# Attention phases re-pipelined: program-ordered TensorE, staged projection steps, later value matmuls, and causal masks added by half-height bf16 matmuls

A Trainium2 kernel in Tile, reviewed for correctness before it was run.

## The reference

~~~python
import numpy as np
import jax
import jax.numpy as jnp
def _softmax(x, axis=-1):
    return jax.nn.softmax(x, axis=axis)
def _gelu(x):
    return jax.nn.gelu(x, approximate=True)
def _silu(x):
    return jax.nn.silu(x)
def _sigmoid(x):
    return jax.nn.sigmoid(x)
def _layernorm(x, axis=-1, eps=1e-05):
    m = jnp.mean(x, axis=axis, keepdims=True)
    v = jnp.var(x, axis=axis, keepdims=True)
    return (x - m) / jnp.sqrt(v + eps)
def _scatter_add(tgt, idx, src, axis=0):
    return tgt.at[idx].add(src)
def _segment_sum(src, seg, n):
    return jax.ops.segment_sum(src, seg, n)
kernel_name = 'mk_hybrid_d1_jaxref_r8_52f1ac'
def setup_inputs(seed: int=0):
    np.random.seed(seed)
    _w = jnp.asarray
    def _L0_attn_a_setup():
        import jax, jax.numpy as jnp
        import numpy as np
        NUM_HEADS = 16
        NUM_KV_HEADS = 4
        ROPE_BASE = 10000.0
        def _rotate_half(x):
            x1 = x[..., ::2]
            x2 = x[..., 1::2]
            return jnp.stack((-x2, x1), axis=-1).reshape(x.shape)
        def apply_rope(x, positions, base):
            head_dim = x.shape[-1]
            inv_freq = 1.0 / base ** (jnp.arange(0, head_dim, 2, dtype=jnp.float32) / head_dim)
            freqs = positions.astype(jnp.float32)[:, None] * inv_freq[None, :]
            cos = jnp.repeat(jnp.cos(freqs), 2, axis=-1)[None, :, None, :]
            sin = jnp.repeat(jnp.sin(freqs), 2, axis=-1)[None, :, None, :]
            return x * cos + _rotate_half(x) * sin
        key = jax.random.key(seed)
        ks = jax.random.split(key, 9)
        B, S, H = (2, 256, 256)
        kvdim = NUM_KV_HEADS * (H // NUM_HEADS)
        s = 0.02
        return {'x': jax.random.normal(ks[0], (B, S, H), jnp.float32), 'Wq': jax.random.normal(ks[1], (H, H), jnp.float32) * s, 'bq': jnp.zeros((H,), jnp.float32), 'Wk': jax.random.normal(ks[2], (kvdim, H), jnp.float32) * s, 'bk': jnp.zeros((kvdim,), jnp.float32), 'Wv': jax.random.normal(ks[3], (kvdim, H), jnp.float32) * s, 'bv': jnp.zeros((kvdim,), jnp.float32), 'Wo': jax.random.normal(ks[4], (H, H), jnp.float32) * s, 'bo': jnp.zeros((H,), jnp.float32)}
    _L0_attn_a_in = _L0_attn_a_setup()
    def _L0_attn_b_setup():
        import jax, jax.numpy as jnp
        import numpy as np
        N_HEADS = 16
        key = jax.random.key(seed)
        ks = jax.random.split(key, 5)
        D = 256
        x = jax.random.normal(ks[0], (2, 256, D), dtype=jnp.float32)
        scale = 1.0 / np.sqrt(D)
        Wq = jax.random.normal(ks[1], (D, D), dtype=jnp.float32) * scale
        Wk = jax.random.normal(ks[2], (D, D), dtype=jnp.float32) * scale
        Wv = jax.random.normal(ks[3], (D, D), dtype=jnp.float32) * scale
        Wo = jax.random.normal(ks[4], (D, D), dtype=jnp.float32) * scale
        return {'x': x, 'Wq': Wq, 'Wk': Wk, 'Wv': Wv, 'Wo': Wo}
    _L0_attn_b_in = _L0_attn_b_setup()
    def _L0_ffn_setup():
        import jax, jax.numpy as jnp
        import numpy as np
        BLOCK_SIZE = 32
        HIDDEN_SIZE = 256
        MLP_DIM = 2048
        NVFP4_LUT = jnp.array([0.0, 0.5, 1.0, 1.5, 2.0, 3.0, 4.0, 6.0, 0.0, -0.5, -1.0, -1.5, -2.0, -3.0, -4.0, -6.0], dtype=jnp.float32)
        def dequant_nvfp4(W_packed, scales, block=BLOCK_SIZE):
            N = W_packed.shape[0]
            low = W_packed & 15
            high = W_packed >> 4 & 15
            idx = jnp.stack([low, high], axis=-1).reshape(N, -1)
            vals = NVFP4_LUT[idx]
            K = vals.shape[1]
            vals = vals.reshape(N, K // block, block) * scales[:, :, None]
            return vals.reshape(N, K)
        key = jax.random.key(seed)
        ks = jax.random.split(key, 7)
        x = jax.random.normal(ks[0], (4, 32, HIDDEN_SIZE), dtype=jnp.float32)
        gate_W_packed = jax.random.randint(ks[1], (MLP_DIM, HIDDEN_SIZE // 2), 0, 32, dtype=jnp.int32)
        gate_scales = jax.random.uniform(ks[2], (MLP_DIM, HIDDEN_SIZE // BLOCK_SIZE), dtype=jnp.float32) * 0.1 + 0.001
        up_W_packed = jax.random.randint(ks[3], (MLP_DIM, HIDDEN_SIZE // 2), 0, 32, dtype=jnp.int32)
        up_scales = jax.random.uniform(ks[4], (MLP_DIM, HIDDEN_SIZE // BLOCK_SIZE), dtype=jnp.float32) * 0.1 + 0.001
        down_W_packed = jax.random.randint(ks[5], (HIDDEN_SIZE, MLP_DIM // 2), 0, 32, dtype=jnp.int32)
        down_scales = jax.random.uniform(ks[6], (HIDDEN_SIZE, MLP_DIM // BLOCK_SIZE), dtype=jnp.float32) * 0.1 + 0.001
        return {'x': x, 'gate_W_packed': gate_W_packed, 'gate_scales': gate_scales, 'up_W_packed': up_W_packed, 'up_scales': up_scales, 'down_W_packed': down_W_packed, 'down_scales': down_scales}
    _L0_ffn_in = _L0_ffn_setup()
    _d = {'L0_attn_a_x': _L0_attn_a_in['x'], 'L0_attn_a_Wq': _L0_attn_a_in['Wq'], 'L0_attn_a_bq': _L0_attn_a_in['bq'], 'L0_attn_a_Wk': _L0_attn_a_in['Wk'], 'L0_attn_a_bk': _L0_attn_a_in['bk'], 'L0_attn_a_Wv': _L0_attn_a_in['Wv'], 'L0_attn_a_bv': _L0_attn_a_in['bv'], 'L0_attn_a_Wo': _L0_attn_a_in['Wo'], 'L0_attn_a_bo': _L0_attn_a_in['bo'], 'L0_attn_b_Wq': _L0_attn_b_in['Wq'], 'L0_attn_b_Wk': _L0_attn_b_in['Wk'], 'L0_attn_b_Wv': _L0_attn_b_in['Wv'], 'L0_attn_b_Wo': _L0_attn_b_in['Wo'], 'L0_ffn_gate_W_packed': _L0_ffn_in['gate_W_packed'], 'L0_ffn_gate_scales': _L0_ffn_in['gate_scales'], 'L0_ffn_up_W_packed': _L0_ffn_in['up_W_packed'], 'L0_ffn_up_scales': _L0_ffn_in['up_scales'], 'L0_ffn_down_W_packed': _L0_ffn_in['down_W_packed'], 'L0_ffn_down_scales': _L0_ffn_in['down_scales']}
    _x0 = _d['L0_attn_a_x']
    _d['L0_attn_a_x'] = jax.random.normal(jax.random.fold_in(jax.random.key(seed), 1), (1, 2048, 256), dtype=_x0.dtype)
    del _x0
    return _d
def reference(L0_attn_a_x, L0_attn_a_Wq, L0_attn_a_bq, L0_attn_a_Wk, L0_attn_a_bk, L0_attn_a_Wv, L0_attn_a_bv, L0_attn_a_Wo, L0_attn_a_bo, L0_attn_b_Wq, L0_attn_b_Wk, L0_attn_b_Wv, L0_attn_b_Wo, L0_ffn_gate_W_packed, L0_ffn_gate_scales, L0_ffn_up_W_packed, L0_ffn_up_scales, L0_ffn_down_W_packed, L0_ffn_down_scales):
    def _L0_attn_a_ref(x, Wq, bq, Wk, bk, Wv, bv, Wo, bo):
        import jax, jax.numpy as jnp
        import numpy as np
        NUM_HEADS = 16
        NUM_KV_HEADS = 4
        ROPE_BASE = 10000.0
        def _rotate_half(x):
            x1 = x[..., ::2]
            x2 = x[..., 1::2]
            return jnp.stack((-x2, x1), axis=-1).reshape(x.shape)
        def apply_rope(x, positions, base):
            head_dim = x.shape[-1]
            inv_freq = 1.0 / base ** (jnp.arange(0, head_dim, 2, dtype=jnp.float32) / head_dim)
            freqs = positions.astype(jnp.float32)[:, None] * inv_freq[None, :]
            cos = jnp.repeat(jnp.cos(freqs), 2, axis=-1)[None, :, None, :]
            sin = jnp.repeat(jnp.sin(freqs), 2, axis=-1)[None, :, None, :]
            return x * cos + _rotate_half(x) * sin
        B, S, hidden = x.shape
        head_dim = hidden // NUM_HEADS
        scale = head_dim ** (-0.5)
        rep = NUM_HEADS // NUM_KV_HEADS
        positions = jnp.arange(S)
        q = (x @ Wq.T + bq).reshape(B, S, NUM_HEADS, head_dim)
        k = (x @ Wk.T + bk).reshape(B, S, NUM_KV_HEADS, head_dim)
        v = (x @ Wv.T + bv).reshape(B, S, NUM_KV_HEADS, head_dim)
        q = apply_rope(q, positions, ROPE_BASE)
        k = apply_rope(k, positions, ROPE_BASE)
        k = jnp.repeat(k, rep, axis=2)
        v = jnp.repeat(v, rep, axis=2)
        scores = jnp.einsum('bthd,bshd->bhts', q, k) * scale
        causal = jnp.tril(jnp.ones((S, S), dtype=bool))
        scores = jnp.where(causal[None, None, :, :], scores, -jnp.inf)
        probs = jax.nn.softmax(scores, axis=-1)
        attended = jnp.einsum('bhts,bshd->bthd', probs, v).reshape(B, S, hidden)
        return attended @ Wo.T + bo
    def _L0_attn_b_ref(x, Wq, Wk, Wv, Wo):
        import jax, jax.numpy as jnp
        import numpy as np
        N_HEADS = 16
        B, S, D = x.shape
        H = N_HEADS
        hd = D // H
        def split_heads(t):
            return t.reshape(B, S, H, hd).transpose(0, 2, 1, 3)
        q = split_heads(x @ Wq.T)
        k = split_heads(x @ Wk.T)
        v = split_heads(x @ Wv.T)
        scores = jnp.einsum('bhqd,bhkd->bhqk', q, k) / jnp.sqrt(jnp.asarray(hd, x.dtype))
        causal = jnp.tril(jnp.ones((S, S), dtype=bool))
        scores = jnp.where(causal[None, None], scores, jnp.asarray(-jnp.inf, scores.dtype))
        attn = jax.nn.softmax(scores, axis=-1)
        out = jnp.einsum('bhqk,bhkd->bhqd', attn, v)
        out = out.transpose(0, 2, 1, 3).reshape(B, S, D)
        return out @ Wo.T
    def _L0_ffn_ref(x, gate_W_packed, gate_scales, up_W_packed, up_scales, down_W_packed, down_scales):
        import jax, jax.numpy as jnp
        import numpy as np
        BLOCK_SIZE = 32
        HIDDEN_SIZE = 256
        MLP_DIM = 2048
        NVFP4_LUT = jnp.array([0.0, 0.5, 1.0, 1.5, 2.0, 3.0, 4.0, 6.0, 0.0, -0.5, -1.0, -1.5, -2.0, -3.0, -4.0, -6.0], dtype=jnp.float32)
        def dequant_nvfp4(W_packed, scales, block=BLOCK_SIZE):
            N = W_packed.shape[0]
            low = W_packed & 15
            high = W_packed >> 4 & 15
            idx = jnp.stack([low, high], axis=-1).reshape(N, -1)
            vals = NVFP4_LUT[idx]
            K = vals.shape[1]
            vals = vals.reshape(N, K // block, block) * scales[:, :, None]
            return vals.reshape(N, K)
        B, S, H = x.shape
        xt = x.reshape(B * S, H)
        Wg = dequant_nvfp4(gate_W_packed, gate_scales)
        Wu = dequant_nvfp4(up_W_packed, up_scales)
        Wd = dequant_nvfp4(down_W_packed, down_scales)
        gate = jnp.einsum('th,nh->tn', xt, Wg)
        up = jnp.einsum('th,nh->tn', xt, Wu)
        gelu = jnp.tanh(0.7978845608028654 * (gate + 0.044715 * gate ** 3)) * gate * 0.5 + gate * 0.5
        inter = gelu * up
        out = jnp.einsum('tn,hn->th', inter, Wd)
        return out.reshape(B, S, H)
    x = L0_attn_a_x
    x = x + _L0_attn_a_ref(_layernorm(x, axis=-1), L0_attn_a_Wq, L0_attn_a_bq, L0_attn_a_Wk, L0_attn_a_bk, L0_attn_a_Wv, L0_attn_a_bv, L0_attn_a_Wo, L0_attn_a_bo)
    x = x + _L0_ffn_ref(_layernorm(x, axis=-1), L0_ffn_gate_W_packed, L0_ffn_gate_scales, L0_ffn_up_W_packed, L0_ffn_up_scales, L0_ffn_down_W_packed, L0_ffn_down_scales)
    x = x + _L0_attn_b_ref(_layernorm(x, axis=-1), L0_attn_b_Wq, L0_attn_b_Wk, L0_attn_b_Wv, L0_attn_b_Wo)
    x = x + _L0_ffn_ref(_layernorm(x, axis=-1), L0_ffn_gate_W_packed, L0_ffn_gate_scales, L0_ffn_up_W_packed, L0_ffn_up_scales, L0_ffn_down_W_packed, L0_ffn_down_scales)
    return x
_drawn_inputs = setup_inputs
def setup_inputs(seed=0):
    import zlib
    import numpy as np
    out = dict(_drawn_inputs(seed))
    spreads = {'L0_attn_a_bq': (0.0, 0.8),
     'L0_attn_a_bk': (0.0, 0.8),
     'L0_attn_a_bv': (0.0, 0.1),
     'L0_attn_a_bo': (0.0, 0.1)}
    factors = {'L0_attn_a_Wq': 8.0,
     'L0_attn_a_Wk': 8.0,
     'L0_attn_a_Wv': 4.695,
     'L0_attn_b_Wq': 6.782,
     'L0_attn_b_Wk': 6.825,
     'L0_attn_b_Wv': 4.538,
     'L0_attn_b_Wo': 4.643}
    for name, (base, spread) in spreads.items():
        noise = np.random.default_rng([zlib.crc32(name.encode()), seed]).standard_normal(out[name].shape)
        drawn = base * np.exp(spread * noise) if base else spread * noise
        out[name] = jnp.asarray(drawn.astype(out[name].dtype))
    for name, factor in factors.items():
        out[name] = (out[name] * factor).astype(out[name].dtype)
    return out
~~~

## The kernel before

This version passed the check below.

~~~python
from contextlib import ExitStack
import concourse.bass as bass
import concourse.tile as tile
from concourse import mybir
from concourse._compat import with_exitstack
from concourse.masks import make_identity
F32 = mybir.dt.float32
F32R = mybir.dt.float32r
U8 = mybir.dt.uint8
U32 = mybir.dt.uint32
I32 = mybir.dt.int32
FP8 = mybir.dt.float8e4
AF = mybir.ActivationFunctionType
ALU = mybir.AluOpType
AX = mybir.AxisListType
PSUM = bass.MemoryType.PSUM
P = 128
S = 2048
D = 256
NH = 16
HD = 16
NKV = 4
NG = NH // 4
MLP = 2048
NFC = MLP // P
TB = 512
NB = S // TB
NT = TB // P
EPS = 1e-5
NEG = -(2.0 ** 127)
QK_SCALE = HD ** -0.5
GELU_A = 0.044715
GELU_C = 0.7978845608028654
VW = HD + 1
V_PAD = 32 - VW
def weave(main, side):
    done = 0
    for n, step in enumerate(main):
        step()
        want = (n + 1) * len(side) // len(main)
        while done < want:
            side[done]()
            done += 1
    while done < len(side):
        side[done]()
        done += 1
@with_exitstack
def tile_hybrid_layers(
    ctx: ExitStack,
    tc: tile.TileContext,
    x: bass.AP,
    wq_a: bass.AP,
    wk_a: bass.AP,
    wv_a: bass.AP,
    wo_a: bass.AP,
    bq: bass.AP,
    bk: bass.AP,
    bv: bass.AP,
    bo: bass.AP,
    wq_b: bass.AP,
    wk_b: bass.AP,
    wv_b: bass.AP,
    wo_b: bass.AP,
    gate_p: bass.AP,
    gate_s: bass.AP,
    up_p: bass.AP,
    up_s: bass.AP,
    down_p: bass.AP,
    down_s: bass.AP,
    rope_cos: bass.AP,
    rope_sin: bass.AP,
    out: bass.AP,
):
    nc = tc.nc
    const = ctx.enter_context(tc.tile_pool(name="const", bufs=1))
    small = ctx.enter_context(tc.tile_pool(name="small", bufs=2))
    psum = ctx.enter_context(tc.tile_pool(name="psum", bufs=1, space=PSUM))
    dram = ctx.enter_context(tc.tile_pool(name="dram", bufs=1, space=bass.MemoryType.DRAM))
    def ps_s():
        return psum.tile([P, 2, 512], F32, tag="s", name="ps_s", bufs=3)
    def ps_av():
        return psum.tile([P, 512], F32, tag="av", name="ps_av")
    def ps_m():
        return psum.tile([P, 512], F32, tag="m", name="ps_m")
    xt = []
    for b in range(NB):
        xb = const.tile([P, NT, D], F32, tag=f"x{b}", name=f"x{b}")
        nc.sync.dma_start(
            out=xb, in_=x[b * TB : (b + 1) * TB, :].rearrange("(t p) d -> p t d", p=P)
        )
        xt.append(xb)
    def load_w(parts, tag, pool):
        width = sum(w.shape[1] for w in parts)
        t = pool.tile([P, 2, width], F32, tag=tag, name=tag)
        at = 0
        for w in parts:
            n = w.shape[1]
            nc.scalar.dma_start(
                out=t[:, :, at : at + n], in_=w.rearrange("(c p) n -> p c n", p=P)
            )
            at += n
        return t
    down_w = ctx.enter_context(ExitStack())
    wd_pool = down_w.enter_context(tc.tile_pool(name="wd1", bufs=1))
    first_w = down_w.enter_context(ExitStack())
    once = first_w.enter_context(tc.tile_pool(name="once", bufs=1))
    wqkv_a = load_w([wq_a, wk_a, wv_a], "wqkv_a", once)
    bqkv = once.tile([P, D + 2 * 64], F32, tag="bqkv", name="bqkv")
    for src, at in ((bq, 0), (bk, D), (bv, D + 64)):
        n = src.shape[1]
        nc.scalar.dma_start(out=bqkv[:, at : at + n], in_=src.broadcast_to([P, n]))
    cos_t = once.tile([P, S // P, HD], F32, tag="cos", name="cos_t")
    sin_t = once.tile([P, S // P, HD], F32, tag="sin", name="sin_t")
    nc.scalar.dma_start(out=cos_t, in_=rope_cos.rearrange("(t p) d -> p t d", p=P))
    nc.scalar.dma_start(out=sin_t, in_=rope_sin.rearrange("(t p) d -> p t d", p=P))
    wo_a_t = load_w([wo_a], "wo_a", once)
    bo_t = once.tile([P, D], F32, tag="bo", name="bo_t")
    nc.scalar.dma_start(out=bo_t, in_=bo.broadcast_to([P, D]))
    wqkv_b = load_w([wq_b, wk_b, wv_b], "wqkv_b", const)
    wo_b_t = load_w([wo_b], "wo_b", const)
    ident = const.tile([P, P], F32, tag="ident", name="ident")
    make_identity(nc, ident)
    ident_r = const.tile([P, P], F32R, tag="ident_r", name="ident_r")
    nc.vector.tensor_copy(ident_r, ident)
    mask_f = once.tile([P, 2, P], F32, tag="mask_f", name="mask_f")
    nc.gpsimd.memset(mask_f, 0.0)
    for k, sign in ((0, -1), (1, 1)):
        nc.gpsimd.affine_select(
            out=mask_f[:, k, :], in_=mask_f[:, k, :], pattern=[[sign, P]],
            compare_op=ALU.is_ge, fill=NEG, base=0, channel_multiplier=-sign,
        )
    masks = const.tile([P, 2, P], F32R, tag="masks", name="masks")
    nc.vector.tensor_copy(masks, mask_f)
    sel_f = once.tile([P, 2, P], F32, tag="sel_f", name="sel_f")
    nc.gpsimd.memset(sel_f, 0.0)
    for p in range(2):
        for r in range(2):
            for h in range(2):
                row = 64 * r + 2 * p + h
                nc.gpsimd.affine_select(
                    out=sel_f[:, p, :], in_=sel_f[:, p, :], pattern=[[0, P]],
                    compare_op=ALU.not_equal, fill=1.0, base=-row, channel_multiplier=1,
                )
    sel = const.tile([P, 2, P], F32R, tag="sel", name="sel")
    nc.vector.tensor_copy(sel, sel_f)
    m_pad = const.tile([P, NT, 2, 64], F32R, tag="m_pad", name="m_pad")
    nc.gpsimd.memset(m_pad.bitcast(F32), 0.0)
    neg_half = const.tile([P, NT], F32, tag="neg_half", name="neg_half")
    nc.gpsimd.memset(neg_half, -0.5)
    wg = const.tile([P, 2, MLP], F32, tag="wg", name="wg")
    wu = const.tile([P, 2, MLP], F32, tag="wu", name="wu")
    wd1 = wd_pool.tile([P, NFC, D], F32, tag="wd", name="wd1")
    wd_kept = dram.tile([P, NFC, D], F32, tag="wd_kept", name="wd_kept")
    def layernorm_stats(xb):
        stats = small.tile([P, NT, 6], F32, tag="stats", name="stats")
        mv = small.tile([P, NT, 2], F32, tag="mv", name="mv")
        for i in range(NT):
            nc.vector.bn_stats(stats[:, i, :], xb[:, i, :])
            nc.vector.bn_aggr(mv[:, i, :], stats[:, i, :])
        ve = small.tile([P, NT], F32, tag="ve", name="ve")
        nc.vector.tensor_scalar(ve, mv[:, :, 1], EPS, None, ALU.add)
        rstd = small.tile([P, NT], F32, tag="rstd", name="rstd")
        nc.gpsimd.tensor_tensor(rstd, ve, neg_half, ALU.pow)
        return mv, rstd
    def normed(xb, i, stats):
        mv, rstd = stats
        xn = small.tile([P, D], F32, tag="xn", name="xn", bufs=3)
        nc.vector.tensor_scalar(
            xn, xb[:, i, :], mv[:, i, 0:1], rstd[:, i : i + 1], ALU.subtract, ALU.mult
        )
        return xn
    def dequant_steps(pool):
        def unpack(src, scale, lo, hi):
            q = pool.tile([P, TB], I32, tag="dq_q", name="dq_q")
            nc.sync.dma_start(out=q, in_=src) if len(src.shape) == 2 else nc.sync.dma_start(
                out=q.rearrange("p (c h) -> p c h", h=D), in_=src
            )
            s = pool.tile([P, TB], F32, tag="dq_s", name="dq_s")
            for r in range(8):
                rows = s[16 * r : 16 * (r + 1), :]
                row = scale(r)
                if len(row.shape) == 3:
                    rows = rows.rearrange("p (c h) -> p c h", h=D)
                nc.gpsimd.dma_start(out=rows, in_=row.broadcast_to(list(rows.shape)))
            b8 = pool.tile([P, TB], U8, tag="dq_b", name="dq_b")
            nc.gpsimd.tensor_copy(b8, q.bitcast(U8).rearrange("p (n k) -> p n k", k=4)[:, :, 0])
            w = b8.bitcast(U32)
            n = TB // 4
            mag, sgn = 0x1C1C1C1C, 0x80808080
            t = pool.tile([P, n], U32, tag="dq_t", name="dq_t")
            v = pool.tile([P, n], U32, tag="dq_v", name="dq_v")
            nc.vector.tensor_scalar(t, w, 2, mag, ALU.logical_shift_left, ALU.bitwise_and)
            nc.vector.tensor_scalar(v, w, 4, sgn, ALU.logical_shift_left, ALU.bitwise_and)
            el = pool.tile([P, n], U32, tag="dq_l", name="dq_l")
            nc.vector.tensor_tensor(el, t, v, ALU.bitwise_or)
            t2 = pool.tile([P, n], U32, tag="dq_t2", name="dq_t2")
            v2 = pool.tile([P, n], U32, tag="dq_v2", name="dq_v2")
            nc.vector.tensor_scalar(t2, w, 2, mag, ALU.logical_shift_right, ALU.bitwise_and)
            nc.vector.tensor_scalar(v2, w, sgn, None, ALU.bitwise_and)
            eh = pool.tile([P, n], U32, tag="dq_h", name="dq_h")
            nc.vector.tensor_tensor(eh, t2, v2, ALU.bitwise_or)
            for bits, to in ((el, lo), (eh, hi)):
                code, sc = bits.bitcast(FP8), s
                if len(to.shape) == 3:
                    code = code.rearrange("p (c h) -> p c h", h=D)
                    sc = sc.rearrange("p (c h) -> p c h", h=D)
                nc.vector.scalar_tensor_tensor(to, code, 64.0, sc, ALU.mult, ALU.mult)
        steps = []
        for k in range(MLP // TB):
            cols = slice(k * TB, (k + 1) * TB)
            for src, sc, w in ((gate_p, gate_s, wg), (up_p, up_s, wu)):
                steps.append(
                    lambda src=src, sc=sc, w=w, cols=cols: unpack(
                        src[:, cols], lambda r: sc[r : r + 1, cols], w[:, 0, cols], w[:, 1, cols]
                    )
                )
        d_p = down_p.rearrange("(c p) h -> p c h", p=P)
        d_s = down_s.rearrange("(c r) h -> r c h", r=8)
        for k in range(4):
            cc = slice(2 * k, 2 * k + 2)
            w = wd1[:, 4 * k : 4 * k + 4, :].rearrange("p (c b) h -> p b c h", b=2)
            steps.append(
                lambda cc=cc, w=w: unpack(
                    d_p[:, cc, :], lambda r: d_s[r : r + 1, cc, :], w[:, 0], w[:, 1]
                )
            )
        return steps
    def attention(first, wqkv, wo_t, extra_steps):
        kvh = NKV if first else NH
        npair = NKV if first else NH // 2
        copies = 4 if first else 2
        nb_h = 1
        vw = kvh * VW + V_PAD
        with ExitStack() as es:
            kv = es.enter_context(tc.tile_pool(name="kv", bufs=1))
            wk = es.enter_context(tc.tile_pool(name="wk", bufs=2))
            extra = extra_steps(wk) if extra_steps else []
            kT, vv = [], []
            for b in range(NB):
                kT.append(kv.tile([P, npair, TB], F32R, tag=f"kT{b}", name=f"kT{b}"))
                v_b = kv.tile([P, NT, vw], F32, tag=f"v{b}", name=f"v{b}")
                nc.gpsimd.memset(v_b, 0.0)
                ones = v_b[:, :, : kvh * VW].rearrange("p t (h c) -> p t h c", c=VW)
                nc.gpsimd.memset(ones[:, :, :, HD : HD + 1], 1.0)
                vv.append(v_b)
            qT, mT, att = {}, {}, {}
            def prep_steps(b):
                xb = xt[b]
                held = {}
                nqk = NH + kvh
                def begin():
                    held["stats"] = layernorm_stats(xb)
                    for g in range(NG):
                        qT[b, g] = wk.tile([P, 2, TB], F32R, tag="qT", name="qT", bufs=NG + 1)
                def project(i):
                    xn = normed(xb, i, held["stats"])
                    if first:
                        nc.gpsimd.tensor_tensor(xb[:, i, :], xb[:, i, :], bo_t, ALU.add)
                    pt = ps_m()
                    for c in range(2):
                        nc.tensor.transpose(
                            pt[:, c * P : (c + 1) * P], xn[:, c * P : (c + 1) * P], ident
                        )
                    xnT = wk.tile([P, 2, P], F32, tag="xnT", name="xnT", bufs=1)
                    nc.scalar.copy(xnT, pt[:, : 2 * P].rearrange("p (c t) -> p c t", c=2))
                    width = wqkv.shape[2]
                    v_to = vv[b][:, i, : kvh * VW].rearrange("p (h c) -> p h c", c=VW)[:, :, :HD]
                    qh = wk.tile([P, NH, 2, 2, HD], F32R, tag="qh", name="qh", bufs=nb_h)
                    kh = wk.tile([P, kvh, copies, 2, HD], F32R, tag="kh", name="kh", bufs=nb_h)
                    held["qh", i], held["kh", i] = qh, kh
                    def halves(q, k, low_engine):
                        qb = q.unsqueeze(2).broadcast_to([P, NH, 2, HD])
                        kb = k.unsqueeze(2).broadcast_to([P, kvh, copies, HD])
                        for of, high, low in (
                            (kb, kh[:, :, :, 0], kh[:, :, :, 1]), (qb, qh[:, :, 0], qh[:, :, 1])
                        ):
                            nc.scalar.copy(high, of)
                            low_engine.tensor_tensor(low, of, high.bitcast(F32), ALU.subtract)
                    if first:
                        pq = ps_s()[:, 0, :]
                        for c in range(2):
                            nc.tensor.matmul(
                                pq[:, :width], lhsT=xnT[:, c, :], rhs=wqkv[:, c, :],
                                start=(c == 0), stop=(c == 1),
                            )
                        qkv = wk.tile([P, width], F32, tag="qkv", name="qkv")
                        nc.vector.tensor_tensor(qkv, pq[:, :width], bqkv, ALU.add)
                        qk = qkv[:, : nqk * HD].rearrange("p (h d) -> p h d", d=HD)
                        t = b * NT + i
                        cos_b = cos_t[:, t : t + 1, :].broadcast_to([P, nqk, HD])
                        m1 = wk.tile([P, nqk, HD], F32, tag="m1", name="m1")
                        nc.gpsimd.tensor_tensor(m1, qk, cos_b, ALU.mult)
                        m2 = wk.tile([P, nqk, HD], F32, tag="m2", name="m2")
                        pair = qk.rearrange("p h (f two) -> p h f two", two=2)
                        m2p = m2.rearrange("p h (f two) -> p h f two", two=2)
                        sin_p = sin_t[:, t : t + 1, :].rearrange("p h (f two) -> p h f two", two=2)
                        for to, of in ((0, 1), (1, 0)):
                            nc.gpsimd.tensor_tensor(
                                m2p[:, :, :, to], pair[:, :, :, of],
                                sin_p[:, :, :, to].broadcast_to([P, nqk, HD // 2]), ALU.mult,
                            )
                        nc.gpsimd.tensor_tensor(m1, m1, m2, ALU.add)
                        halves(m1[:, :NH], m1[:, NH:], nc.vector)
                        nc.scalar.copy(
                            v_to, qkv[:, nqk * HD :].rearrange("p (h d) -> p h d", d=HD)
                        )
                    else:
                        pt = ps_s()
                        pq, pv = pt[:, 0, :], pt[:, 1, :]
                        for c in range(2):
                            nc.tensor.matmul(
                                pq, lhsT=xnT[:, c, :], rhs=wqkv[:, c, : 2 * D],
                                start=(c == 0), stop=(c == 1),
                            )
                        for c in range(2):
                            nc.tensor.matmul(
                                pv[:, :D], lhsT=xnT[:, c, :], rhs=wqkv[:, c, 2 * D :],
                                start=(c == 0), stop=(c == 1),
                            )
                        heads = pq.rearrange("p (h d) -> p h d", d=HD)
                        halves(heads[:, :NH], heads[:, NH:], nc.vector)
                        nc.scalar.copy(v_to, pv[:, :D].rearrange("p (h d) -> p h d", d=HD))
                def turn_q(i):
                    pt = ps_s()
                    for pr in range(NH // 2):
                        rows = held["qh", i][:, 2 * pr : 2 * pr + 2]
                        nc.tensor.matmul(
                            pt[:, pr // 4, (pr % 4) * P : (pr % 4 + 1) * P],
                            lhsT=rows.rearrange("p h s c d -> p (h s c d)"), rhs=ident_r,
                            start=True, stop=True,
                        )
                    for n in range(2):
                        for g in (2 * n, 2 * n + 1):
                            nc.scalar.copy(
                                qT[b, g][:, :, i * P : (i + 1) * P],
                                pt[:, n, (g % 2) * 2 * P : (g % 2 + 1) * 2 * P].rearrange(
                                    "p (r t) -> p r t", r=2
                                ),
                            )
                def turn_k(i):
                    pt = ps_s()
                    for pr in range(npair):
                        n = kvh // npair
                        rows = held["kh", i][:, n * pr : n * pr + n]
                        nc.tensor.matmul(
                            pt[:, pr // 4, (pr % 4) * P : (pr % 4 + 1) * P],
                            lhsT=rows.rearrange("p h c s d -> p (h c s d)"), rhs=ident_r,
                            start=True, stop=True,
                        )
                    for n in range(npair // 4):
                        nc.scalar.copy(
                            kT[b][:, 4 * n : 4 * n + 4, i * P : (i + 1) * P],
                            pt[:, n, :].rearrange("p (r t) -> p r t", r=4),
                        )
                steps = [begin]
                for i in range(NT):
                    steps += [lambda f=f, i=i: f(i) for f in (project, turn_k, turn_q)]
                return steps
            def key_rows(c, g, p, r, at):
                return kT[c][64 * r : 64 * r + 64, g if first else 2 * g + p, at]
            def max_steps(b, g):
                held = {}
                def begin():
                    held["mx"] = wk.tile([P, NT, 4, NB], F32, tag="mx", name="mx")
                def scores(i, c, p):
                    w = TB if c < b else (i + 1) * P
                    pt = ps_s()
                    for r in range(2):
                        nc.tensor.matmul(
                            pt[:, r, :w],
                            lhsT=qT[b, g][64 * r : 64 * r + 64, p, i * P : (i + 1) * P],
                            rhs=key_rows(c, g, p, r, slice(0, w)),
                            start=True, stop=(c < b),
                        )
                    if c == b:
                        for r in range(2):
                            nc.tensor.matmul(
                                pt[:, r, w - P : w], lhsT=ident_r, rhs=masks[:, 0, :],
                                start=False, stop=True,
                            )
                    nc.vector.tensor_reduce(
                        held["mx"][:, i, 2 * p : 2 * p + 2, c], pt[:, :, :w], AX.X, ALU.max
                    )
                def end():
                    nm = wk.tile([P, NT, 4], F32, tag="nm", name="nm")
                    nc.vector.tensor_reduce(
                        nm, held["mx"][:, :, :, : b + 1], AX.X, ALU.max, negate=True
                    )
                    to = m_pad[:, :, :, :4].rearrange("q t r (p s) -> q t p r s", s=2)
                    of = nm.rearrange("q t (p r) -> q t p r", r=2)
                    nc.vector.tensor_copy(to[:, :, :, :, 0], of)
                    nc.vector.tensor_tensor(
                        to[:, :, :, :, 1], of, to[:, :, :, :, 0].bitcast(F32), ALU.subtract
                    )
                    pt = ps_m()
                    for i in range(NT):
                        nc.tensor.matmul(
                            pt[:, i * P : (i + 1) * P],
                            lhsT=m_pad[:, i].rearrange("p r c -> p (r c)"), rhs=ident_r,
                            start=True, stop=True,
                        )
                    mT[b, g] = wk.tile([P, TB], F32R, tag="mT", name="mT")
                    nc.scalar.copy(mT[b, g], pt)
                return (
                    [begin]
                    + [
                        lambda i=i, c=c, p=p: scores(i, c, p)
                        for i in range(NT) for c in range(b + 1) for p in range(2)
                    ]
                    + [end]
                )
            def value_steps(b, g):
                nk = NT * (b + 1)
                held = {"pending": None}
                def begin():
                    held["av"] = ps_av()
                def values():
                    kt, q0, es_ = held["pending"]
                    for j in range(4):
                        h = g if first else 4 * g + j
                        nc.tensor.matmul(
                            held["av"][32 * j : 32 * j + 32, q0:],
                            lhsT=vv[kt // NT][:, kt % NT, h * VW : h * VW + 32],
                            rhs=es_[j // 2][:, j % 2, q0:],
                            start=(kt == 0), stop=(kt == nk - 1),
                        )
                def pair(kt, p):
                    q0 = max(0, kt - NT * b) * P
                    diagonal = kt >= NT * b
                    keys = slice((kt % NT) * P, (kt % NT + 1) * P)
                    pt = ps_s()
                    for r in range(2):
                        nc.tensor.matmul(
                            pt[:, r, q0:], lhsT=key_rows(kt // NT, g, p, r, keys),
                            rhs=qT[b, g][64 * r : 64 * r + 64, p, q0:], start=True, stop=False,
                        )
                    for r in range(2):
                        nc.tensor.matmul(
                            pt[:, r, q0:], lhsT=sel[64 * r : 64 * r + 64, p, :],
                            rhs=mT[b, g][64 * r : 64 * r + 64, q0:],
                            start=False, stop=not diagonal,
                        )
                    if diagonal:
                        for r in range(2):
                            nc.tensor.matmul(
                                pt[:, r, q0 : q0 + P], lhsT=ident_r, rhs=masks[:, 1, :],
                                start=False, stop=True,
                            )
                    e = wk.tile([P, 2, TB], F32, tag="e", name="e", bufs=4)
                    nc.scalar.activation(e[:, :, q0:], pt[:, :, q0:], AF.Exp, scale=QK_SCALE)
                    if p == 0:
                        held["es"] = [e]
                        if held["pending"] is not None:
                            values()
                    else:
                        held["pending"] = (kt, q0, held["es"] + [e])
                def end():
                    values()
                    o = wk.tile([P, TB], F32, tag="o", name="o", bufs=1)
                    nc.scalar.copy(o, held["av"])
                    pt = ps_m()
                    for i in range(NT):
                        nc.tensor.transpose(
                            pt[:, i * P : (i + 1) * P], o[:, i * P : (i + 1) * P], ident
                        )
                    heads = pt.rearrange("p (t j c) -> p t j c", t=NT, c=32)
                    rec = wk.tile([P, NT, 4], F32, tag="rec", name="rec")
                    nc.vector.reciprocal(rec, heads[:, :, :, HD])
                    if g == 0:
                        att[b] = wk.tile([P, NT, NG, 4, HD], F32, tag="att", name="att", bufs=1)
                    nc.vector.tensor_tensor(
                        att[b][:, :, g], heads[:, :, :, :HD],
                        rec.unsqueeze(3).broadcast_to([P, NT, 4, HD]), ALU.mult,
                    )
                return (
                    [begin]
                    + [lambda kt=kt, p=p: pair(kt, p) for kt in range(nk) for p in range(2)]
                    + [end]
                )
            def out_steps(b):
                def project(i):
                    flat = att[b][:, i].rearrange("p g j c -> p (g j c)")
                    pt = ps_m()
                    for c in range(2):
                        nc.tensor.transpose(
                            pt[:, c * P : (c + 1) * P], flat[:, c * P : (c + 1) * P], ident
                        )
                    aT = wk.tile([P, 2, P], F32, tag="aT", name="aT", bufs=1)
                    nc.scalar.copy(aT, pt[:, : 2 * P].rearrange("p (c t) -> p c t", c=2))
                    po = ps_s()[:, 0, :]
                    for c in range(2):
                        nc.tensor.matmul(
                            po[:, :D], lhsT=aT[:, c, :], rhs=wo_t[:, c, :],
                            start=(c == 0), stop=(c == 1),
                        )
                    nc.vector.tensor_tensor(xt[b][:, i, :], po[:, :D], xt[b][:, i, :], ALU.add)
                return [lambda i=i: project(i) for i in range(NT)]
            units = [(b, g) for b in range(NB) for g in range(NG)]
            for step in prep_steps(0) + max_steps(0, 0):
                step()
            per_unit = -(-len(extra) // (len(units) // 2))
            for n, (b, g) in enumerate(units):
                side = []
                if g == 0 and b > 0:
                    side += out_steps(b - 1)
                side += extra[n * per_unit : (n + 1) * per_unit]
                if n + 1 < len(units):
                    nb, ng = units[n + 1]
                    if nb > b:
                        side += prep_steps(nb)
                    side += max_steps(nb, ng)
                weave(value_steps(b, g), side)
            for step in out_steps(NB - 1):
                step()
    def mlp(last, wd):
        with tc.tile_pool(name="ff", bufs=2) as ff:
            xnT = {}
            def prep_steps(b):
                held = {}
                def begin():
                    held["stats"] = layernorm_stats(xt[b])
                    xnT[b] = ff.tile([P, 2, TB], F32, tag="xnT", name="xnT")
                def turn(i):
                    xn = normed(xt[b], i, held["stats"]).rearrange("p (f two) -> p two f", two=2)
                    pt = ps_m()
                    for c in range(2):
                        nc.tensor.transpose(pt[:, c * P : (c + 1) * P], xn[:, c, :], ident)
                    nc.scalar.copy(
                        xnT[b][:, :, i * P : (i + 1) * P],
                        pt[:, : 2 * P].rearrange("p (c t) -> p c t", c=2),
                    )
                return [begin] + [lambda i=i: turn(i) for i in range(NT)]
            for step in prep_steps(0):
                step()
            for b in range(NB):
                inter = ff.tile([P, NFC, TB], F32, tag="inter", name="inter")
                def features(fc, b=b, inter=inter):
                    pt = ps_s()
                    for k, w in ((0, wg), (1, wu)):
                        for c in range(2):
                            nc.tensor.matmul(
                                pt[:, k, :], lhsT=w[:, c, fc * P : (fc + 1) * P],
                                rhs=xnT[b][:, c, :], start=(c == 0), stop=(c == 1),
                            )
                    gate, up = pt[:, 0, :], pt[:, 1, :]
                    sq = ff.tile([P, TB], F32, tag="sq", name="sq")
                    nc.scalar.activation(sq, gate, AF.Square)
                    po = ff.tile([P, TB], F32, tag="po", name="po")
                    nc.gpsimd.tensor_scalar(po, sq, GELU_A, 1.0, ALU.mult, ALU.add)
                    u = ff.tile([P, TB], F32, tag="u", name="u")
                    nc.vector.tensor_tensor(u, gate, po, ALU.mult)
                    th = ff.tile([P, TB], F32, tag="th", name="th")
                    nc.scalar.activation(th, u, AF.Tanh, scale=GELU_C)
                    a = ff.tile([P, TB], F32, tag="a", name="a")
                    nc.vector.scalar_tensor_tensor(a, th, 1.0, gate, ALU.add, ALU.mult)
                    nc.vector.scalar_tensor_tensor(
                        inter[:, fc, :], a, 0.5, up, ALU.mult, ALU.mult
                    )
                weave(
                    [lambda fc=fc: features(fc) for fc in range(NFC)],
                    prep_steps(b + 1) if b + 1 < NB else [],
                )
                for i in range(NT):
                    po = ps_m() if i % 2 else ps_av()
                    for fc in range(NFC):
                        nc.tensor.matmul(
                            po[:, :D], lhsT=inter[:, fc, i * P : (i + 1) * P], rhs=wd[:, fc, :],
                            start=(fc == 0), stop=(fc == NFC - 1),
                        )
                    nc.vector.tensor_tensor(xt[b][:, i, :], po[:, :D], xt[b][:, i, :], ALU.add)
                    if last:
                        r = (b * NT + i) * P
                        nc.sync.dma_start(out=out[r : r + P, :], in_=xt[b][:, i, :])
    attention(True, wqkv_a, wo_a_t, dequant_steps)
    first_w.close()
    nc.sync.dma_start(out=wd_kept, in_=wd1)
    mlp(False, wd1)
    down_w.close()
    attention(False, wqkv_b, wo_b_t, None)
    with tc.tile_pool(name="wd2", bufs=1) as pool:
        wd2 = pool.tile([P, NFC, D], F32, tag="wd", name="wd2")
        nc.sync.dma_start(out=wd2, in_=wd_kept)
        mlp(True, wd2)
def kernel(**inputs):
    import numpy as np
    import concourse.bacc as bacc
    from concourse.bass_utils import run_bass_kernel_spmd
    def weight(name):
        return np.ascontiguousarray(np.asarray(inputs[name]).T)
    def row(name):
        return np.ascontiguousarray(inputs[name]).reshape(1, -1)
    def features(name):
        a = np.asarray(inputs[name]).T
        a = a.reshape(a.shape[0], MLP // 256, P, 2).transpose(0, 1, 3, 2)
        return np.ascontiguousarray(a).reshape(-1, MLP)
    inv_freq = np.float32(1.0) / np.float32(10000.0) ** (
        np.arange(0, HD, 2, dtype=np.float32) / np.float32(HD)
    )
    freqs = np.arange(S, dtype=np.float32)[:, None] * inv_freq[None, :]
    cos = np.repeat(np.cos(freqs), 2, axis=1)
    sin = np.stack((-np.sin(freqs), np.sin(freqs)), axis=-1).reshape(S, HD)
    a, b, f = "L0_attn_a_", "L0_attn_b_", "L0_ffn_"
    arrays = {
        "x": np.ascontiguousarray(inputs[a + "x"]).reshape(S, D),
        "wq_a": weight(a + "Wq"), "wk_a": weight(a + "Wk"), "wv_a": weight(a + "Wv"),
        "wo_a": weight(a + "Wo"),
        "bq": row(a + "bq"), "bk": row(a + "bk"), "bv": row(a + "bv"), "bo": row(a + "bo"),
        "wq_b": weight(b + "Wq"), "wk_b": weight(b + "Wk"), "wv_b": weight(b + "Wv"),
        "wo_b": weight(b + "Wo"),
        "gate_p": features(f + "gate_W_packed"), "gate_s": features(f + "gate_scales"),
        "up_p": features(f + "up_W_packed"), "up_s": features(f + "up_scales"),
        "down_p": weight(f + "down_W_packed"), "down_s": weight(f + "down_scales"),
        "rope_cos": np.ascontiguousarray(cos, dtype=np.float32),
        "rope_sin": np.ascontiguousarray(sin, dtype=np.float32),
    }
    nc = bacc.Bacc("TRN2", target_bir_lowering=False, num_devices=1)
    args = [
        nc.dram_tensor(name, v.shape, mybir.dt.from_np(v.dtype), kind="ExternalInput").ap()
        for name, v in arrays.items()
    ]
    args.append(nc.dram_tensor("out", (S, D), F32, kind="ExternalOutput").ap())
    with tile.TileContext(nc) as tc:
        tile_hybrid_layers(tc, *args)
    r = run_bass_kernel_spmd(nc, [arrays], core_ids=[0])
    return r.results[0]["out"].reshape(1, S, D)
~~~

## The change

The change aims to keep TensorE fed during both attention layers by fixing its instruction order with `tc.manual_schedule` and writing the steps so that each product is consumed a step or more after it is requested. Projection and output work is split into stages interleaved by `staged`. Value matmuls trail the score matmuls by a whole key tile, and the max transpose and final division move past the points where TensorE would wait. The causal mask becomes two 64-row bf16 matmuls per bank, ordered so that the two halves of the array work on different PSUM banks.

~~~diff
--- before.py
+++ after.py
@@ -5,8 +5,9 @@
 from concourse._compat import with_exitstack
 from concourse.masks import make_identity
 F32 = mybir.dt.float32
 F32R = mybir.dt.float32r
+BF16 = mybir.dt.bfloat16
 U8 = mybir.dt.uint8
 U32 = mybir.dt.uint32
 I32 = mybir.dt.int32
 FP8 = mybir.dt.float8e4
@@ -32,13 +33,20 @@
 GELU_A = 0.044715
 GELU_C = 0.7978845608028654
 VW = HD + 1
 V_PAD = 32 - VW
-def weave(main, side):
+def staged(stages, n):
+    return [
+        lambda f=f, i=at - k: f(i)
+        for at in range(n + len(stages) - 1)
+        for k, f in reversed(list(enumerate(stages)))
+        if 0 <= at - k < n
+    ]
+def weave(main, side, rest=0):
     done = 0
     for n, step in enumerate(main):
         step()
-        want = (n + 1) * len(side) // len(main)
+        want = min(len(side), -(-(n + 1) * len(side) // max(1, len(main) - rest)))
         while done < want:
             side[done]()
             done += 1
     while done < len(side):
@@ -128,10 +136,12 @@
         nc.gpsimd.affine_select(
             out=mask_f[:, k, :], in_=mask_f[:, k, :], pattern=[[sign, P]],
             compare_op=ALU.is_ge, fill=NEG, base=0, channel_multiplier=-sign,
         )
-    masks = const.tile([P, 2, P], F32R, tag="masks", name="masks")
+    masks = const.tile([P, 2, P], BF16, tag="masks", name="masks")
     nc.vector.tensor_copy(masks, mask_f)
+    ident_b = const.tile([P, P], BF16, tag="ident_b", name="ident_b")
+    nc.vector.tensor_copy(ident_b, ident)
     sel_f = once.tile([P, 2, P], F32, tag="sel_f", name="sel_f")
     nc.gpsimd.memset(sel_f, 0.0)
     for p in range(2):
         for r in range(2):
@@ -234,8 +244,9 @@
         with ExitStack() as es:
             kv = es.enter_context(tc.tile_pool(name="kv", bufs=1))
             wk = es.enter_context(tc.tile_pool(name="wk", bufs=2))
             extra = extra_steps(wk) if extra_steps else []
+            es.enter_context(tc.manual_schedule(engines={mybir.EngineType.PE}))
             kT, vv = [], []
             for b in range(NB):
                 kT.append(kv.tile([P, npair, TB], F32R, tag=f"kT{b}", name=f"kT{b}"))
                 v_b = kv.tile([P, NT, vw], F32, tag=f"v{b}", name=f"v{b}")
@@ -251,19 +262,24 @@
                 def begin():
                     held["stats"] = layernorm_stats(xb)
                     for g in range(NG):
                         qT[b, g] = wk.tile([P, 2, TB], F32R, tag="qT", name="qT", bufs=NG + 1)
-                def project(i):
-                    xn = normed(xb, i, held["stats"])
+                def norm(i):
+                    held["xn", i] = normed(xb, i, held["stats"])
                     if first:
                         nc.gpsimd.tensor_tensor(xb[:, i, :], xb[:, i, :], bo_t, ALU.add)
+                def turn_x(i):
+                    xn = held["xn", i]
                     pt = ps_m()
                     for c in range(2):
                         nc.tensor.transpose(
                             pt[:, c * P : (c + 1) * P], xn[:, c * P : (c + 1) * P], ident
                         )
                     xnT = wk.tile([P, 2, P], F32, tag="xnT", name="xnT", bufs=1)
                     nc.scalar.copy(xnT, pt[:, : 2 * P].rearrange("p (c t) -> p c t", c=2))
+                    held["xnT", i] = xnT
+                def project(i):
+                    xnT = held["xnT", i]
                     width = wqkv.shape[2]
                     v_to = vv[b][:, i, : kvh * VW].rearrange("p (h c) -> p h c", c=VW)[:, :, :HD]
                     qh = wk.tile([P, NH, 2, 2, HD], F32R, tag="qh", name="qh", bufs=nb_h)
                     kh = wk.tile([P, kvh, copies, 2, HD], F32R, tag="kh", name="kh", bufs=nb_h)
@@ -351,14 +367,22 @@
                         nc.scalar.copy(
                             kT[b][:, 4 * n : 4 * n + 4, i * P : (i + 1) * P],
                             pt[:, n, :].rearrange("p (r t) -> p r t", r=4),
                         )
-                steps = [begin]
-                for i in range(NT):
-                    steps += [lambda f=f, i=i: f(i) for f in (project, turn_k, turn_q)]
-                return steps
+                def turn_kq(i):
+                    turn_k(i)
+                    turn_q(i)
+                return [begin] + staged([norm, turn_x, project, turn_kq], NT)
             def key_rows(c, g, p, r, at):
                 return kT[c][64 * r : 64 * r + 64, g if first else 2 * g + p, at]
+            def add_mask(pt, kind, at):
+                for turn in range(2):
+                    for r in range(2):
+                        rows = slice(64 * (r ^ turn), 64 * (r ^ turn) + 64)
+                        nc.tensor.matmul(
+                            pt[:, r, at : at + P], lhsT=ident_b[rows, :], rhs=masks[rows, kind, :],
+                            start=False, stop=(turn == 1),
+                        )
             def max_steps(b, g):
                 held = {}
                 def begin():
                     held["mx"] = wk.tile([P, NT, 4, NB], F32, tag="mx", name="mx")
@@ -372,17 +396,13 @@
                             rhs=key_rows(c, g, p, r, slice(0, w)),
                             start=True, stop=(c < b),
                         )
                     if c == b:
-                        for r in range(2):
-                            nc.tensor.matmul(
-                                pt[:, r, w - P : w], lhsT=ident_r, rhs=masks[:, 0, :],
-                                start=False, stop=True,
-                            )
+                        add_mask(pt, 0, w - P)
                     nc.vector.tensor_reduce(
                         held["mx"][:, i, 2 * p : 2 * p + 2, c], pt[:, :, :w], AX.X, ALU.max
                     )
-                def end():
+                def gather():
                     nm = wk.tile([P, NT, 4], F32, tag="nm", name="nm")
                     nc.vector.tensor_reduce(
                         nm, held["mx"][:, :, :, : b + 1], AX.X, ALU.max, negate=True
                     )
@@ -391,8 +411,9 @@
                     nc.vector.tensor_copy(to[:, :, :, :, 0], of)
                     nc.vector.tensor_tensor(
                         to[:, :, :, :, 1], of, to[:, :, :, :, 0].bitcast(F32), ALU.subtract
                     )
+                def turn():
                     pt = ps_m()
                     for i in range(NT):
                         nc.tensor.matmul(
                             pt[:, i * P : (i + 1) * P],
@@ -406,17 +427,17 @@
                     + [
                         lambda i=i, c=c, p=p: scores(i, c, p)
                         for i in range(NT) for c in range(b + 1) for p in range(2)
                     ]
-                    + [end]
-                )
+                    + [gather]
+                ), turn
             def value_steps(b, g):
                 nk = NT * (b + 1)
-                held = {"pending": None}
-                def begin():
-                    held["av"] = ps_av()
+                held = {"pending": []}
                 def values():
-                    kt, q0, es_ = held["pending"]
+                    kt, q0, es_ = held["pending"].pop(0)
+                    if kt == 0:
+                        held["av"] = ps_av()
                     for j in range(4):
                         h = g if first else 4 * g + j
                         nc.tensor.matmul(
                             held["av"][32 * j : 32 * j + 32, q0:],
@@ -440,25 +461,22 @@
                             rhs=mT[b, g][64 * r : 64 * r + 64, q0:],
                             start=False, stop=not diagonal,
                         )
                     if diagonal:
-                        for r in range(2):
-                            nc.tensor.matmul(
-                                pt[:, r, q0 : q0 + P], lhsT=ident_r, rhs=masks[:, 1, :],
-                                start=False, stop=True,
-                            )
+                        add_mask(pt, 1, q0)
                     e = wk.tile([P, 2, TB], F32, tag="e", name="e", bufs=4)
                     nc.scalar.activation(e[:, :, q0:], pt[:, :, q0:], AF.Exp, scale=QK_SCALE)
                     if p == 0:
                         held["es"] = [e]
-                        if held["pending"] is not None:
-                            values()
                     else:
-                        held["pending"] = (kt, q0, held["es"] + [e])
+                        held["pending"].append((kt, q0, held["es"] + [e]))
                 def end():
                     values()
                     o = wk.tile([P, TB], F32, tag="o", name="o", bufs=1)
                     nc.scalar.copy(o, held["av"])
+                    held["o"] = o
+                def divide():
+                    o = held["o"]
                     pt = ps_m()
                     for i in range(NT):
                         nc.tensor.transpose(
                             pt[:, i * P : (i + 1) * P], o[:, i * P : (i + 1) * P], ident
@@ -471,47 +489,59 @@
                     nc.vector.tensor_tensor(
                         att[b][:, :, g], heads[:, :, :, :HD],
                         rec.unsqueeze(3).broadcast_to([P, NT, 4, HD]), ALU.mult,
                     )
-                return (
-                    [begin]
-                    + [lambda kt=kt, p=p: pair(kt, p) for kt in range(nk) for p in range(2)]
-                    + [end]
-                )
+                steps = []
+                for kt in range(nk):
+                    steps += [lambda kt=kt, p=p: pair(kt, p) for p in range(2)]
+                    if kt:
+                        steps.append(values)
+                return steps, end, divide
             def out_steps(b):
-                def project(i):
+                held = {}
+                def turn(i):
                     flat = att[b][:, i].rearrange("p g j c -> p (g j c)")
                     pt = ps_m()
                     for c in range(2):
                         nc.tensor.transpose(
                             pt[:, c * P : (c + 1) * P], flat[:, c * P : (c + 1) * P], ident
                         )
                     aT = wk.tile([P, 2, P], F32, tag="aT", name="aT", bufs=1)
                     nc.scalar.copy(aT, pt[:, : 2 * P].rearrange("p (c t) -> p c t", c=2))
+                    held[i] = aT
+                def project(i):
                     po = ps_s()[:, 0, :]
                     for c in range(2):
                         nc.tensor.matmul(
-                            po[:, :D], lhsT=aT[:, c, :], rhs=wo_t[:, c, :],
+                            po[:, :D], lhsT=held[i][:, c, :], rhs=wo_t[:, c, :],
                             start=(c == 0), stop=(c == 1),
                         )
                     nc.vector.tensor_tensor(xt[b][:, i, :], po[:, :D], xt[b][:, i, :], ALU.add)
-                return [lambda i=i: project(i) for i in range(NT)]
+                return staged([turn, project], NT)
             units = [(b, g) for b in range(NB) for g in range(NG)]
-            for step in prep_steps(0) + max_steps(0, 0):
+            steps, turn = max_steps(0, 0)
+            for step in prep_steps(0) + steps + [turn]:
                 step()
             per_unit = -(-len(extra) // (len(units) // 2))
+            late = []
             for n, (b, g) in enumerate(units):
-                side = []
+                side, late, turn = late, [], None
                 if g == 0 and b > 0:
                     side += out_steps(b - 1)
                 side += extra[n * per_unit : (n + 1) * per_unit]
                 if n + 1 < len(units):
                     nb, ng = units[n + 1]
                     if nb > b:
                         side += prep_steps(nb)
-                    side += max_steps(nb, ng)
-                weave(value_steps(b, g), side)
-            for step in out_steps(NB - 1):
+                    steps, turn = max_steps(nb, ng)
+                    side += steps
+                steps, end, divide = value_steps(b, g)
+                weave(steps, side, rest=3)
+                if turn:
+                    turn()
+                end()
+                late = [divide]
+            for step in late + out_steps(NB - 1):
                 step()
     def mlp(last, wd):
         with tc.tile_pool(name="ff", bufs=2) as ff:
             xnT = {}
~~~

## The check

The check is the build for the chip, then a run in the instruction-level simulator with its race detector on. The run must end, and the outputs must be finite and agree with the reference within bounds. The ways it can end:

A. it passes
B. a data race: two accesses to the same memory (SBUF, PSUM or DRAM) that nothing orders, a PSUM bank conflict among them
C. a semaphore race: a wait that different increments can meet, or an increment or clear that is not ordered with a wait and can change what the wait sees
D. deadlock or hang: instructions wait on each other for ever, whether the build finds the cycle, the simulator stops, or the run times out
E. NaN or inf turns up in an output or on the way
F. wrong values: finite, but they differ from the reference by more than the check allows
G. a read of memory that was never written or still holds another tile's data, or an access out of bounds
H. the build refuses the kernel: no space, an operand or instruction that the hardware rules do not allow, or a check of the builder such as low-precision accumulation
I. the chip stops the program with an error

## The review, before the run

**TensorE order against slots.** With TensorE pinned to program order, a deadlock needs a tile whose last reader is written after the first write of the tile that reuses its slot. Each affected tag was checked.

- `staged([norm, turn_x, project, turn_kq], NT)` runs the deepest stage first. At step 3 the order is `turn_kq(0)`, `project(1)`, `turn_x(2)`, `norm(3)`.
- `xnT` has one slot, and `project(i)` precedes `turn_x(i+1)`. `qh` and `kh` have one each, and `turn_kq(i)` precedes `project(i+1)`. `xn` has three slots and at most two live.
- `e` has `bufs=4`. The order is pair(0,0), pair(0,1), pair(1,0), pair(1,1), `values`, so exactly four tiles are live. The fifth is written after the first `values()` frees two.
- `qT` has five slots. The next block's four are written in unit (b,3), when only `qT[b, 3]` of the old block is still needed.
- `mT` has two slots: the next unit's tile is written by `turn()` after the current unit's last pair.
- `o` (one slot) is written in `end()` and read by `divide`, the first side step of the next unit, well before the next `end()`.
- `att` (one slot): `divide(b-1,3)` and then `out_steps(b-1)` run in unit (b,0). `divide(b,0)` allocates the new tile in unit (b,1).
- `aT` (one slot): `project(i)` precedes `turn(i+1)`.
- PSUM `s`, `m` and `av` take 6+1+1 = 8 banks. Each `s` and `m` tile is filled and drained inside one step. `av` is taken at `kt == 0` and drained in `end()`.

Program order is therefore a legal schedule for every tag.

**Pending values.** `steps` holds nk-1 calls of `values` and `end()` makes one more, against nk appends. The pops are first-in first-out, so `start=(kt == 0)` and `stop=(kt == nk - 1)` fall on the right matmuls. At `kt == 0`, `q0` is 0, so the whole `av` width is opened.

**weave.** `want` is now rounded up and capped at `len(side)`. The main list has 3nk-1 ≥ 11 steps, so `len(main) - rest` is at least 8. The trailing loop still drains `side`, so `gather` always precedes `turn()`. The next `gather` is written after that `turn()`, so `m_pad` has only an ordinary tracked write-after-read. In the MLP the prep merely starts earlier, and `xnT` there has two slots.

**Mask matmuls.** `ident_b[rows, :]` and `masks[rows, kind, :]` share 64 partitions starting at 0 or 64. Each product adds the mask to its own 64 output rows and zero to the rest, so two turns add every row once. `NEG` is -2^127, exact in bf16, and 0·NEG is a zero. The target columns were opened by the score matmul with `start=True`, so `start=False` accumulates. Only the last turn sets `stop`.

The Trainium skill's page "PSUM — Partial Sum Buffer" reports an error when different row tiles write one bank at the same time. The order here is low→bank 0, high→bank 1, high→bank 0, low→bank 1. The third matmul needs the upper rows that the second is using. The page "TensorE: Matmul & The Clock Gate" says matmuls start and end in program order, so the first has ended by then. The same argument covers the fourth against the second. Swapping the `turn` and `r` loops would have lost this.

**Data order.** `norm` reads `xb[:, i, :]` before the GpSimd add of `bo_t`. `begin` has already taken statistics over the block. `turn_kq` fills `kT[nb]` before any `scores` of that block. The `mx` columns read in `gather` are all written for c ≤ b.

**Space and numerics.** `masks` shrinks by 512 B per partition and `ident_b` adds 256 B. No other tag grows. The arithmetic is otherwise unchanged, apart from exact mask additions.

**Least trust.** `add_mask`, where two row tiles feed one bank and safety rests on TensorE order alone. After it comes `tc.manual_schedule`, whose exact build rules the code does not show.

Chances: A 0.80, B 0.05, C 0.01, D 0.05, E 0.01, F 0.02, G 0.01, H 0.04, I 0.01.
Forecast: A

## The result

The version failed with a data race.

~~~text
PsumBankConflict: PSUM bank conflict (core 0): PE WRITE(ps_s_380) and the earlier PE WRITE(ps_s_380) both use PSUM bank 1, partitions 0-31, and nothing orders them: the earlier instruction is PE instruction #68 and engine PE is only synchronized with PE instructions through #52. PSUM collision: two Tensor Engine matmuls from different row tiles (stationary operands at SBUF partitions 0 and 64, tiling mode 64x128) write the same PSUM bank quadrant (partitions 0-127 and 0-127) without ordering. The PE array runs different row tiles of one tiling mode concurrently; on trn2 this is NRT error 1004 (PSUM_COLLISION) at 4 or more fp32 columns per matmul and silently wrong sums at 1-2 columns. Order the two with a semaphore wait, or put them on different banks. (neuron-cc's scheduler fences such pairs, in a pass concourse does not run; Tile serializes the accesses to each PSUM bank.)
Prior Instruction I-383 :  PE Matmult out=[dt.float32@ps_s_380_set:[[1024, 128], [1, 128]]] in=[dt.bfloat16@masks_117_set:[[256, 64], [1, 128]], dt.bfloat16@ident_b_119_set:[[128, 64], [1, 128]]] start_tensor_calc=False stop_tensor_calc=False tile_size=(64, 128) tile_position=(0, 0) ldweights=False 
Current Instruction I-385 :  PE Matmult out=[dt.float32@ps_s_380_set:[[1024, 128], [1, 128]]] in=[dt.bfloat16@masks_117_set+16384:[[256, 64], [1, 128]], dt.bfloat16@ident_b_119_set+8192:[[128, 64], [1, 128]]] start_tensor_calc=False stop_tensor_calc=True tile_size=(64, 128) tile_position=(64, 0) ldweights=False 
~~~

## The repair

A later version passed the same check. Against the failing version:

~~~diff
--- before.py
+++ after.py
@@ -375,13 +375,11 @@
             def key_rows(c, g, p, r, at):
                 return kT[c][64 * r : 64 * r + 64, g if first else 2 * g + p, at]
             def add_mask(pt, kind, at):
-                for turn in range(2):
-                    for r in range(2):
-                        rows = slice(64 * (r ^ turn), 64 * (r ^ turn) + 64)
-                        nc.tensor.matmul(
-                            pt[:, r, at : at + P], lhsT=ident_b[rows, :], rhs=masks[rows, kind, :],
-                            start=False, stop=(turn == 1),
-                        )
+                for r in range(2):
+                    nc.tensor.matmul(
+                        pt[:, r, at : at + P], lhsT=ident_b, rhs=masks[:, kind, :],
+                        start=False, stop=True,
+                    )
             def max_steps(b, g):
                 held = {}
                 def begin():
~~~

## Why

**The fault.** `add_mask` lets two row tiles write each PSUM bank. Its operand rows are `64 * (r ^ turn)`, while its output bank is chosen by `r` in `pt[:, r, at : at + P]`. The four trips run in this order:

1. turn 0, r 0: rows 0–63, half 0 of the tile, `stop` false
2. turn 0, r 1: rows 64–127, half 1, `stop` false
3. turn 1, r 0: rows 64–127, half 0, `stop` true
4. turn 1, r 1: rows 0–63, half 1, `stop` true

Trips 1 and 3 share one bank and trips 2 and 4 share the other, each pair from opposite halves of the array. The code writes no wait between them, and the message shows that none was added between trips 1 and 3.

**Matching the message.** I-383 reads `masks_117_set` and `ident_b_119_set` at offset 0, has `tile_position=(0, 0)` and does not stop: this is trip 1. I-385 reads them at +16384 (64 rows of 256) and +8192 (64 rows of 128), has `tile_position=(64, 0)` and stops: this is trip 3. Both write `ps_s_380_set` with no offset, so they write half 0 of the tile, which the tool places in bank 1.

The unshifted mask operand means `kind` 0, so the caller is `scores`. The unshifted output means `w - P` is 0, so `i` is 0. The printed operands do not give `b`, `g` or `p`.

The earlier write is PE instruction #68, and PE is synchronized with its own instructions only through #52. The checker therefore treats the two writes as unordered. Being issued in order on one engine does not count, because the array runs different row tiles of one tiling mode concurrently.

**Why the earlier kernel passed.** There the mask matmul used all of `ident_r`, a 128-row contraction. The 64-row matmuls, score and `sel` alike, take rows `64 * r` into half `r`. Each bank then had a single 64-row tile. The change broke that one-to-one pairing.

**The repair.** It removes the `turn` loop and the row slices. Each half now gets one matmul with `lhsT=ident_b, rhs=masks[:, kind, :]` and `stop=True`. A 128-row contraction uses the whole array, so no opposite row tile is left to meet in a bank. The same mask is added, since the identity's two halves together are the full identity.

This cures the fault and does not merely silence the check: the conflicting pair no longer exists. It covers the `pair` call with `kind` 1 as well.

The bf16 `masks` and `ident_b`, `tc.manual_schedule`, `staged`, the new `weave` and the delayed value matmuls all stay in the passing version. None of them is enough to cause the failure.

**Not settled.** The message says that Tile serializes the accesses to each PSUM bank, yet this pair had no wait. Whether the same `add_mask` would have received one without `tc.manual_schedule` was not run. Trip 3 also meets the score matmul that opened half 0 from rows 0–63, and trip 4 meets its counterpart in half 1. The printed message names only the pair above, and whether those others would be reported was not run. Ordering trips 1 and 3 with a semaphore wait, as the tool suggests, was not run either.

## On a chip

It could do harm on a chip: the Trainium skill's page "PSUM — Partial Sum Buffer" records that matmuls from different row tiles of one tiling mode into one bank and quadrant raise error 1004 at four or more fp32 columns, and these write 128. Nothing shown measures this exact order, with a matmul on the other bank between the two writes, so whether they overlap on every run is open.

## The review in hindsight

The review named `add_mask` as the place deserving least trust, cited the rule about row tiles and listed the four matmuls correctly. It then closed the suspicion with "matmuls start and end in program order, so the first has ended by then."

That step does not follow. Starting and ending in order says that the third ends after the first; it does not say that the third starts after the first has ended. The Trainium skill's page "TensorE: Matmul & The Clock Gate" describes row tiles whose matmuls start about 4 ns apart and run concurrently, and one matmul's drain overlapping the next one's fill. Waiting for the upper rows ties the third matmul to the second's use of those rows; it does not show that the first's writes to the bank have drained.

The missing test was to look for a wait between trips 1 and 3 of `add_mask`. All four trips are PE matmuls in a row, with no other engine's result in between, so no such dependence brings a wait and the code writes none; the review did not ask whether Tile would add one, and the message shows that it did not. Comparing `64 * (r ^ turn)` with the score matmul's `64 * r` also shows the bank meeting a second row tile for the first time.

Nothing in the run or the repair contradicts the slot, pending-value and `weave` checks.

## What to carry to other kernels

When a change splits a matmul's contraction into 64-row or 32-row pieces, list for each PSUM bank which row tiles write it. If two row tiles of one tiling mode reach the same bank and quadrant, they need an ordering between them, such as a semaphore wait or an explicit drain, or a layout without the pair, such as separate banks or a full-height matmul in their place. Issue order on TensorE, and in-order start and end, are not such an ordering. Interleaving the pieces across two banks does not supply one either.
